# A change to a kernel

A Trainium2 kernel in Tile for eight cores. Each change is traced through the code before it is run; then its result is given, and at the end why.

## The inputs

From the reference program:

~~~python
kernel_name = 'mk_audio_tower_d1_tok_audfeat2048_r4_5bfe39'
~~~

The reference program's inputs, by name, type and shape, before any split over the cores:

~~~text
x: bfloat16 [64, 750, 1]
L0_tok_W: bfloat16 [512, 128]
L0_tok_b: bfloat16 [512]
L0_attn_Wq: bfloat16 [512, 512]
L0_attn_Wk: bfloat16 [512, 128]
L0_attn_Wv: bfloat16 [512, 128]
L0_attn_Wo: bfloat16 [512, 512]
L0_ffn_gate_w: bfloat16 [8, 512]
L0_ffn_gate_bias: bfloat16 [8]
L0_ffn_shared_gw: bfloat16 [1408, 512]
L0_ffn_shared_dw: bfloat16 [512, 704]
L0_ffn_up_w: bfloat16 [8, 704, 512]
L0_ffn_down_w: bfloat16 [8, 512, 352]
~~~

## The kernel

This version passes the check below.

~~~python
import numpy as np
import concourse.bass as bass
import concourse.tile as tile
from concourse import mybir
F32 = mybir.dt.float32
BF = mybir.dt.bfloat16
ACT = mybir.ActivationFunctionType
ALU = mybir.AluOpType
AX = mybir.AxisListType
CORES = ("core_a", "core_b", "hbm")
T = 80
NB = 8
NP = 10
C = 512
EPS = 1e-5
GROUPS = [list(range(8))]
HSC = 88
CH = [(0, 48), (48, 32)]
WARM = (28, 4, 4, 2, 6, 4, 5, 3, 12, 9)
SCALE = float(1.0 / np.sqrt(32.0))
def input_shard_spec():
    return {
        "x": (CORES, None, None),
        "L0_ffn_up_w": (CORES, None, None),
        "L0_ffn_down_w": (CORES, None, None),
    }
def _np_bf(a):
    import ml_dtypes
    return np.ascontiguousarray(a, dtype=np.float32).astype(ml_dtypes.bfloat16)
def _consts():
    ident = np.eye(128, dtype=np.float32)
    ones = np.ones((128, 128), np.float32)
    rot = np.zeros((128, 128), np.float32)
    for r in range(128):
        rot[r ^ 16, r] = 1.0
    negid = -np.eye(128, T, dtype=np.float32)
    b = np.arange(T) // NP
    mask = np.zeros((128, T), np.float32)
    mask[:T] = np.where(b[:, None] == b[None, :], 0.0, -1e30)
    rep = np.zeros((128, 4, 128), np.float32)
    for n in range(4):
        for g in range(4):
            for d in range(32):
                rep[32 * n + d, n, 32 * g + d] = 1.0
    cb = np.concatenate([ident, ones, rot], axis=1)
    ind = (np.arange(NB)[:, None] == b[None, :]).astype(np.float32)
    oi = np.ones((128, T), np.float32)
    oi[T:T + NB] = ind
    cb2 = np.concatenate([negid, mask, rep.reshape(128, 512), oi], axis=1)
    bm = np.tile(-1e30 * (1.0 - ind), (1, 16))
    freqs = 1.0 / 10000.0 ** (np.arange(0, 32, 2, dtype=np.float32) / 32)
    emb = np.outer(np.arange(NP, dtype=np.float32), freqs)
    cos = np.concatenate([np.cos(emb), np.cos(emb)], -1)
    sin = np.concatenate([-np.sin(emb), np.sin(emb)], -1)
    cosT = np.tile(np.tile(cos, (NB, 1)).T, (4, 1))
    sinT = np.tile(np.tile(sin, (NB, 1)).T, (4, 1))
    cf = np.concatenate([cosT, sinT], axis=1).astype(np.float32)
    sel = np.zeros((8, 8, 128), np.float32)
    for e in range(8):
        sel[e, e, :] = 1.0
    return cb, cb2, cf, sel, bm
def kernel(tc, ins, outs):
    nc = tc.nc
    with tc.sbuf_pool(name="sb", bufs=1) as sb, tc.psum_pool(name="ps", bufs=1) as ps:
        with tc.manual_schedule(
            engines={mybir.EngineType.PE, mybir.EngineType.Activation, mybir.EngineType.DVE}
        ):
            _body(tc, nc, sb, ps, ins, outs[0])
def _body(tc, nc, sb, ps, ins, out):
    x = ins["x"]
    tokW, tokb = ins["L0_tok_W"], ins["L0_tok_b"]
    Wq, Wk, Wv, Wo = (ins["L0_attn_W" + s] for s in "qkvo")
    gw, gb = ins["L0_ffn_gate_w"], ins["L0_ffn_gate_bias"]
    sgw, sdw = ins["L0_ffn_shared_gw"], ins["L0_ffn_shared_dw"]
    upw, dnw = ins["L0_ffn_up_w"], ins["L0_ffn_down_w"]
    cb_np, cb2_np, cf_np, sel_np, bm_np = _consts()
    cb_d = nc.inline_tensor(_np_bf(cb_np), name="const_bf")
    cb2_d = nc.inline_tensor(_np_bf(cb2_np), name="const_bf2")
    cf_d = nc.inline_tensor(cf_np, name="const_f32")
    bm_d = nc.inline_tensor(_np_bf(bm_np), name="const_bm")
    sel_d = nc.inline_tensor(_np_bf(sel_np), name="const_sel")
    mm = nc.tensor.matmul
    def B(i, shape, dt, name):
        return ps.tile(shape, dt, tag="B%d" % i, name=name)
    wz = sb.tile([128, 512], BF, name="wz")
    nc.vector.memset(wz[:], 0.0)
    wT = sb.tile([128, 1, C], BF, name="wT")
    nc.sync.dma_start_transpose(wT[:], tokW[:, :])
    wT = wT[:, 0, :]
    cb = sb.tile([128, 384], BF, name="cb")
    bt = sb.tile([1, C], BF, name="bt")
    nc.scalar.dma_start(out=bt[:], in_=tokb[:].rearrange("(o f) -> o f", o=1))
    nc.scalar.dma_start(out=cb[:, 0:128], in_=cb_d[:, 0:128])
    nc.scalar.dma_start(out=cb[:, 128:384], in_=cb_d[:, 128:384])
    ident, ones, rot = cb[:, 0:128], cb[:, 128:256], cb[:, 256:384]
    nc.scalar.preload_act_table_set("natural_log_exp_and_others")
    xt = sb.tile([T, 128], BF, name="xt")
    xf = x[:, :, :].flatten()
    xap = bass.AP(tensor=xf.tensor, offset=xf.offset, ap=[[750, NB], [64, NP], [1, 128]])
    nc.gpsimd.dma_start(out=xt[:], in_=xap)
    wk = sb.tile([128, 4, 128], BF, name="wk")
    nc.sync.dma_start(out=wk[:], in_=Wk[:, :].rearrange("(p k) f -> p k f", k=4))
    wq = sb.tile([128, 4, C], BF, name="wq")
    nc.sync.dma_start(out=wq[:], in_=Wq[:, :].rearrange("(p k) f -> p k f", k=4))
    cf = sb.tile([128, 160], F32, name="cf")
    nc.sync.dma_start(out=cf[:], in_=cf_d[:, :])
    cosT, sinT = cf[:, 0:T], cf[:, T:2 * T]
    cb2 = sb.tile([128, 752], BF, name="cb2")
    nc.sync.dma_start(out=cb2[:], in_=cb2_d[:, :])
    negid, mask, oi = cb2[:, 0:80], cb2[:, 80:160], cb2[:T + NB, 672:752]
    bd = sb.tile([T + NB, 4, 4, T], BF, name="bd")
    nc.sync.dma_start(out=bd[T:T + NB, :, :, :].rearrange("p g n t -> p (g n t)"), in_=bm_d[:, :])
    wv = sb.tile([128, 4, 128], BF, name="wv")
    nc.sync.dma_start(out=wv[:], in_=Wv[:, :].rearrange("(p k) f -> p k f", k=4))
    wo = sb.tile([128, 4, C], BF, name="wo")
    for n in range(4):
        nc.sync.dma_start(
            out=wo[32 * n:32 * n + 32, :, :],
            in_=Wo[128 * n:128 * n + 128, :].rearrange("(g d) c -> d g c", g=4),
        )
    gwn = sb.tile([8, C], BF, name="gwn")
    nc.gpsimd.dma_start(out=gwn[:], in_=gw[:, :])
    gbb = sb.tile([T, 8], BF, name="gbb")
    nc.gpsimd.dma_start(out=gbb[:], in_=gb[:].partition_broadcast(T))
    upT = sb.tile([128, 4, 704], BF, name="upT")
    nc.sync.dma_start_transpose(upT[:], upw[0, :, :])
    dT = sb.tile([128, 3, C], BF, name="dT")
    nc.sync.dma_start_transpose(dT[:, 0:2, :], dnw[0, :, 0:256])
    nc.sync.dma_start_transpose(dT[:, 2:3, :], dnw[0, :, 224:352])
    sgT = sb.tile([128, 4, 1408], BF, name="sgT")
    nc.sync.dma_start_transpose(sgT[:], sgw[:, :])
    pid = nc.sync.partition_id()
    sdn = sb.tile([128, 4, HSC], BF, name="sdn")
    nc.sync.dma_start(out=sdn[:], in_=sdw[:, :].rearrange("(m p) h -> p m h", m=4)[:, :, bass.ds(pid * HSC, HSC)])
    sel = sb.tile([8, 128], BF, name="sel")
    nc.sync.dma_start(out=sel[:], in_=sel_d[bass.ds(pid, 1), :, :].rearrange("o p f -> (o p) f"))
    nc.gpsimd.memset(dT[0:32, 2, :], 0.0)
    epst = sb.tile([128, 1], F32, name="epst")
    nc.gpsimd.memset(epst[:], EPS)
    io = sb.tile([T, 8], F32, name="io")
    nc.gpsimd.iota(io[:], pattern=[[1, 8]], base=0, channel_multiplier=0, allow_small_or_imprecise_dtypes=True)
    def heat(t, n, w=128):
        for _ in range(n):
            mm(t[:, 0:w], lhsT=wz[:, 0:128], rhs=wz[:, 0:w], start=True, stop=True)
    warm = B(0, [128, 512], F32, "warm")
    heat(warm, WARM[0])
    tp = B(1, [128, T], BF, "tp")
    nc.tensor.transpose(tp[:], xt[:], ident[:T, :T])
    junk = sb.tile([128, C], BF, name="junk")
    junk2 = sb.tile([1, C], BF, name="junk2")
    nmb = sb.tile([1, 1], F32, name="nmb")
    bc = sb.tile([1, C], BF, name="bc")
    nc.scalar.activation(junk2[:], bt[:], ACT.Identity, scale=-1.0 / C, accum_out=nmb[:])
    def centre(dst, src, nm):
        m_ = sb.tile([128, 1], F32, name="nm" + nm)
        nc.vector.tensor_scalar(junk[:], src, -1.0 / C, 0.0, op0=ALU.mult, op1=ALU.add, accum_out=m_[:])
        nc.vector.tensor_scalar(dst, src, m_[:], None, op0=ALU.add)
    wTc = sb.tile([128, C], BF, name="wTc")
    centre(wTc[:], wT, "w")
    xT = sb.tile([128, T], BF, name="xT")
    nc.vector.tensor_copy(xT[:], tp[:])
    nc.vector.tensor_scalar(bc[:], bt[:], nmb[:], None, op0=ALU.add)
    def embed(dst, w, bias, ms, last, step=False):
        def cols(t, m):
            return t.rearrange("p (q f) -> p f q", f=4)[:, m, :] if step else t[:, 128 * m:128 * m + 128]
        for i, m in enumerate(ms):
            mm(dst[:, i, :], lhsT=cols(bias, m), rhs=ones[0:1, :T], start=(i == 0), stop=False)
        for i, m in enumerate(ms):
            mm(dst[:, i, :], lhsT=cols(w, m), rhs=xT[:], start=False, stop=(last and i == len(ms) - 1))
    heat(warm, WARM[1])
    gwp = B(7, [128, 4, 8], BF, "gwp")
    for k in range(4):
        nc.tensor.transpose(gwp[:, k, :], gwn[:, 128 * k:128 * k + 128], ident[:8, :8])
    hp = [B(2 + i, [128, 2, T], F32, "hp%d" % i) for i in range(2)]
    for i in range(2):
        embed(hp[i], wTc[:], bc[:], (2 * i, 2 * i + 1), True, True)
    gwT = sb.tile([128, 4, 8], BF, name="gwT")
    nc.vector.tensor_copy(gwT[:], gwp[:])
    hc = sb.tile([128, 4, T], BF, name="hc")
    nc.vector.tensor_copy(hc[:, 0:2, :], hp[0][:])
    nc.scalar.copy(hc[:, 2:4, :], hp[1][:])
    heat(warm, WARM[2])
    kp = B(5, [128, T], F32, "kp")
    for k in range(4):
        mm(kp[:], lhsT=wk[:, k, :], rhs=hc[:, k, :], start=(k == 0), stop=(k == 3))
    sq = sb.tile([128, 4, T], BF, name="sq")
    nc.scalar.activation(sq[:, 0:2, :], hc[:, 0:2, :], ACT.Square)
    nc.vector.tensor_tensor(sq[:, 2:4, :], hc[:, 2:4, :], hc[:, 2:4, :], op=ALU.mult)
    kb = sb.tile([128, T], BF, name="kb")
    nc.vector.tensor_copy(kb[:], kp[:])
    ss = B(7, [128, T], F32, "ss")
    for k in range(4):
        mm(ss[:], lhsT=ones, rhs=sq[:, k, :], start=(k == 0), stop=(k == 3))
    kr = B(6, [128, T], F32, "kr")
    mm(kr[:], lhsT=rot, rhs=kb[:], start=True, stop=True)
    rb = sb.tile([128, T], F32, name="rb")
    nc.scalar.activation(rb[:], ss[:], ACT.Ln, scale=1.0 / C, bias=epst[:])
    nc.scalar.activation(rb[:], rb[:], ACT.Exp, scale=-0.5)
    qp = B(4, [128, 4, T], F32, "qp")
    heat(warm, WARM[3])
    for n in range(4):
        for k in range(4):
            mm(qp[:, n, :], lhsT=wq[:, k, 128 * n:128 * n + 128], rhs=hc[:, k, :],
               start=(n == 0 and k == 0), stop=(n == 3 and k == 3))
    qb = sb.tile([128, 4, T], BF, name="qb")
    nc.scalar.copy(qb[:], qp[:])
    cs_ = sb.tile([128, 2, T], BF, name="cs_")
    nc.vector.tensor_tensor(cs_[:, 0, :], cosT, rb[:], op=ALU.mult)
    nc.vector.tensor_tensor(cs_[:, 1, :], sinT, rb[:], op=ALU.mult)
    kt = sb.tile([128, 3, T], BF, name="kt")
    nc.vector.tensor_tensor(kt[:, 0, :], kb[:], cs_[:, 0, :], op=ALU.mult)
    nc.vector.tensor_tensor(kt[:, 1, :], kr[:], cs_[:, 1, :], op=ALU.mult)
    nc.vector.tensor_tensor(kt[:, 2, :], kt[:, 0, :], kt[:, 1, :], op=ALU.add)
    heat(warm, WARM[4])
    qr = B(5, [128, 4, T], F32, "qr")
    mm(qr[:], lhsT=rot, rhs=qb[:], start=True, stop=True)
    krp = B(6, [128, 4, T], F32, "krp")
    for n in range(4):
        mm(krp[:, n, :], lhsT=cb2[:, 160 + 128 * n:288 + 128 * n], rhs=kt[:, 2, :], start=(n == 0), stop=(n == 3))
    sc1 = B(7, [T, 1], F32, "sc1")
    for k in range(4):
        mm(sc1[:], lhsT=sq[:, k, :], rhs=ones[:, 0:1], start=(k == 0), stop=(k == 3))
    heat(warm, WARM[5])
    maskb = mask[:T].unsqueeze(1).to_broadcast([T, 4, T])
    S = [B(i, [T, 4, T], F32, "S%d" % i) for i in range(4)]
    for g in range(4):
        mm(S[g][:], lhsT=ident[:T, :T], rhs=maskb, start=True, stop=False)
    kT = sb.tile([128, 4, T], BF, name="kT")
    nc.scalar.copy(kT[:], krp[:])
    q1 = sb.tile([128, 4, T], BF, name="q1")
    q2 = sb.tile([128, 4, T], BF, name="q2")
    qT = sb.tile([128, 4, T], BF, name="qT")
    nc.vector.tensor_tensor(q1[:], qb[:], cs_[:, 0:1, :].to_broadcast([128, 4, T]), op=ALU.mult)
    nc.vector.tensor_tensor(q2[:], qr[:], cs_[:, 1:2, :].to_broadcast([128, 4, T]), op=ALU.mult)
    nc.vector.tensor_tensor(qT[:], q1[:], q2[:], op=ALU.add)
    rc = sb.tile([T, 1], F32, name="rc")
    nc.scalar.activation(rc[:], sc1[:], ACT.Ln, scale=1.0 / C, bias=epst[:T])
    nc.scalar.activation(rc[:], rc[:], ACT.Exp, scale=-0.5)
    for n in range(4):
        for g in range(4):
            r = slice(32 * g, 32 * g + 32)
            mm(S[g][:, n, :], lhsT=qT[r, n, :], rhs=kT[r, n, :], start=False, stop=(n == 3))
    vp = B(7, [T, 128], F32, "vp")
    for k in range(4):
        mm(vp[:], lhsT=hc[:, k, :], rhs=wv[:, k, :], start=(k == 0), stop=(k == 3))
    v = sb.tile([T, 128], BF, name="v")
    nc.scalar.activation(v[:], vp[:], ACT.Copy, scale=rc[:])
    ST = [B((4, 5, 6, 7)[g], [T, 4, T], F32, "ST%d" % g) for g in range(4)]
    for n in range(4):
        for g in range(4):
            r = slice(32 * g, 32 * g + 32)
            mm(ST[g][:, n, :], lhsT=kT[r, n, :], rhs=qT[r, n, :], start=(n == 0), stop=False)
    negb = negid[:T].unsqueeze(1).to_broadcast([T, 4, T])
    mx = [sb.tile([T, 4], BF, name="mx%d" % g) for g in range(4)]
    def row_max(g):
        nc.vector.reduce_max(mx[g][:], S[g][:], axis=AX.X)
    def diag(g, eng):
        eng.tensor_tensor(bd[:T, g, :, :], negb, mx[g][:].unsqueeze(2).to_broadcast([T, 4, T]), op=ALU.mult)
    row_max(0)
    diag(0, nc.gpsimd)
    row_max(1)
    row_max(2)
    diag(1, nc.vector)
    diag(2, nc.gpsimd)
    row_max(3)
    diag(3, nc.vector)
    woc = sb.tile([128, 4, C], BF, name="woc")
    for g in range(4):
        centre(woc[:, g, :], wo[:, g, :], "o%d" % g)
    z_ps = B(0, [128, 4, T], F32, "z_ps")
    y_ps = B(1, [128, 4, T], F32, "y_ps")
    h2 = [B(2 + i, [128, 2, T], F32, "h2%d" % i) for i in range(2)]
    pT = sb.tile([T, 4, 4, T], BF, name="pT")
    rz = sb.tile([128, 4, T], F32, name="rz")
    yT = sb.tile([128, 4, T], BF, name="yT")
    def probs(g):
        mm(ST[g][:], lhsT=oi, rhs=bd[:, g, :, :], start=False, stop=True)
        nc.scalar.activation(pT[:, g, :, :], ST[g][:], ACT.Exp, scale=SCALE)
    def values(gs):
        for n in range(4):
            rows = slice(32 * n, 32 * n + 32)
            mm(z_ps[rows, gs, :], lhsT=ones[:T, 0:32], rhs=pT[:, gs, n, :], start=True, stop=True)
        for n in range(4):
            rows = slice(32 * n, 32 * n + 32)
            mm(y_ps[rows, gs, :], lhsT=v[:, rows], rhs=pT[:, gs, n, :], start=True, stop=True)
    def normalise(gs):
        nc.scalar.activation(rz[:, gs, :], z_ps[:, gs, :], ACT.Ln)
        nc.scalar.activation(rz[:, gs, :], rz[:, gs, :], ACT.Exp, scale=-1.0)
    def heat3(t, n):
        for _ in range(n):
            mm(t[:], lhsT=wz[:, 0:128], rhs=wz[:, 0:t.shape[1] * t.shape[2]].rearrange("p (a b) -> p a b", a=t.shape[1]), start=True, stop=True)
    lo, hi = slice(0, 2), slice(2, 4)
    heat3(z_ps, WARM[6])
    probs(0)
    for i in range(2):
        embed(h2[i], wTc[:], bc[:], (2 * i, 2 * i + 1), False)
    probs(1)
    heat3(z_ps, WARM[7])
    probs(2)
    values(lo)
    probs(3)
    normalise(lo)
    sp = B(4, [128, 4, T], F32, "sp")
    embed(sp, wT, bt[:], range(4), False)
    values(hi)
    normalise(hi)
    ss2 = B(5, [128, T], F32, "ss2")
    heat(ss2, WARM[8], T)
    nc.vector.tensor_tensor(yT[:, lo, :], y_ps[:, lo, :], rz[:, lo, :], op=ALU.mult)
    nc.vector.tensor_tensor(yT[:, hi, :], y_ps[:, hi, :], rz[:, hi, :], op=ALU.mult)
    sq2 = sb.tile([128, 4, T], BF, name="sq2")
    for m in range(4):
        for g in range(4):
            mm(h2[m // 2][:, m % 2, :], lhsT=woc[:, g, 128 * m:128 * m + 128], rhs=yT[:, g, :],
               start=False, stop=(g == 3 and m % 2 == 1))
        if m % 2:
            nc.scalar.activation(sq2[:, m - 1:m + 1, :], h2[m // 2][:], ACT.Square)
    for m in range(2):
        for g in range(4):
            mm(sp[:, m, :], lhsT=wo[:, g, 128 * m:128 * m + 128], rhs=yT[:, g, :], start=False, stop=False)
    for k in range(4):
        mm(ss2[:], lhsT=ones, rhs=sq2[:, k, :], start=(k == 0), stop=(k == 3))
    rb2 = sb.tile([128, T], F32, name="rb2")
    nc.scalar.activation(rb2[:], ss2[:], ACT.Ln, scale=1.0 / C, bias=epst[:])
    nc.scalar.activation(rb2[:], rb2[:], ACT.Exp, scale=-0.5)
    for m in range(2, 4):
        for g in range(4):
            mm(sp[:, m, :], lhsT=wo[:, g, 128 * m:128 * m + 128], rhs=yT[:, g, :], start=False, stop=(g == 3 and m == 3))
    hot = B(7, [128, 512], F32, "hot")
    heat(hot, WARM[9])
    xg, ot, rcv, fsb, ev = [], [], [], [], []
    mine = sb.tile([128, T // 16, 4, 16], BF, name="mine")
    for c, (c0, tn) in enumerate(CH):
        xg.append(sb.tile([128, 8, 4 * tn], BF, name="xg%d" % c))
        ot.append(sb.tile([128, 8, 4, tn], BF, name="ot%d" % c))
        rcv.append(sb.tile([128, 8, 4 * tn], BF, name="rcv%d" % c))
        fsb.append(sb.tile([tn, C], BF, name="fsb%d" % c))
        ev.append(sb.tile([tn, 8, C], BF, name="ev%d" % c))
    wm = sb.tile([8, T], BF, name="wm")
    shr = sb.tile([HSC, 8, T], BF, name="shr")
    wg = sb.tile([8, 8, T], BF, name="wg")
    nch = len(CH)
    idf = sb.tile([8, 8], F32, name="idf")
    nc.vector.tensor_copy(idf[:], ident[:8, :8])
    base = sb.tile([128, 4, T], F32, name="base")
    with tc.collective(
        replica_groups=GROUPS,
        shared_outs=[t[:] for t in xg + rcv + ev + [wg, shr]],
        sems=3 * nch + 2,
    ) as cc:
        for c, (c0, tn) in enumerate(CH):
            us = slice(c0 // 16, (c0 + tn) // 16)
            for i in range(2):
                nc.vector.tensor_tensor(
                    mine[:, us, 2 * i:2 * i + 2, :].rearrange("p u k t -> p k u t"),
                    h2[i][:, :, c0:c0 + tn].rearrange("p k (u t) -> p k u t", t=16),
                    rb2[:, c0:c0 + tn].rearrange("p (u t) -> p u t", t=16).unsqueeze(1).to_broadcast([128, 2, tn // 16, 16]),
                    op=ALU.mult,
                )
            inc = cc.remote_dma_broadcast_einops(
                xg[c][:], mine[:, us, :, :].rearrange("p u k t -> p (u k t)"), remote_sem=cc.sems[c],
                repeat="R p f -> S p R f",
            )
            cc.wait_inc(cc.sems[c], inc, acquire=[xg[c][:]])
        lp = B(5, [8, T], F32, "lp")
        for k in range(4):
            mm(lp[:], lhsT=gwT[:, k, :], rhs=mine[:, :, k, :], start=(k == 0), stop=(k == 3))
        lT = sb.tile([8, T], F32, name="lT")
        nc.scalar.activation(lT[:], lp[:], ACT.Exp, scale=-1.0)
        nc.scalar.preload_act_table_set("silu_and_others")
        lq = B(5, [T, 8], F32, "lq")
        nc.tensor.transpose(lq[:], lT[:], idf[:])
        shh = sb.tile([HSC, 8, T], BF, name="shh")
        sgs = sb.tile([HSC, 8, T], BF, name="sgs")
        for q, (bg, bu) in enumerate(((6, 2), (7, 3))):
            pg, pu = B(bg, [HSC, 4, T], F32, "pg"), B(bu, [HSC, 4, T], F32, "pu")
            for dst, o0 in ((pg, 704), (pu, 0)):
                for i in range(4):
                    o = o0 + HSC * (4 * q + i)
                    for k in range(4):
                        mm(dst[:, i, :], lhsT=sgT[:, k, o:o + HSC], rhs=mine[:, :, k, :], start=(k == 0), stop=(k == 3))
            h = slice(4 * q, 4 * q + 4)
            nc.scalar.activation(sgs[:, h, :], pg[:], ACT.Silu)
            if q == 0:
                sc = sb.tile([T, 8], F32, name="sc")
                nc.vector.tensor_scalar_add(sc[:], lq[:], 1.0)
                nc.vector.reciprocal(sc[:], sc[:])
                sl = sb.tile([T, 8], F32, name="sl")
                nc.vector.tensor_tensor(sl[:], sc[:], gbb[:], op=ALU.add)
                m8 = sb.tile([T, 8], F32, name="m8")
                i8 = sb.tile([T, 8], mybir.dt.uint32, name="i8")
                nc.vector.max(m8[:], sl[:])
                nc.vector.max_index(i8[:], m8[:], sl[:])
            nc.vector.tensor_tensor(shh[:, h, :], pu[:], sgs[:, h, :], op=ALU.mult)
        fi = sb.tile([T, 2], F32, name="fi")
        nc.vector.tensor_copy(fi[:], i8[:, 0:2])
        w1 = sb.tile([T, 8], F32, name="w1")
        w2 = sb.tile([T, 8], F32, name="w2")
        sm = sb.tile([T, 1], F32, name="sm")
        nc.vector.scalar_tensor_tensor(w1[:], io[:], fi[:, 0:1], sc[:], op0=ALU.is_equal, op1=ALU.mult)
        nc.vector.scalar_tensor_tensor(w2[:], io[:], fi[:, 1:2], sc[:], op0=ALU.is_equal, op1=ALU.mult)
        nc.vector.scalar_tensor_tensor(w1[:], w1[:], 1.0, w2[:], op0=ALU.mult, op1=ALU.add, accum_out=sm[:])
        nc.vector.reciprocal(sm[:], sm[:])
        wb = sb.tile([T, 8], BF, name="wb")
        nc.vector.tensor_scalar_mul(wb[:], w1[:], sm[:])
        sinc = cc.remote_dma_broadcast_einops(
            shr[:], shh[:], remote_sem=cc.sems[3 * nch + 1], rearrange="R p S f -> S p R f"
        )
        cc.wait_inc(cc.sems[3 * nch + 1], sinc, acquire=[shr[:]])
        sdp = B(6, [HSC, C], BF, "sdp")
        dl = sb.tile([HSC, C], BF, name="dl")
        for m in range(4):
            nc.tensor.transpose(sdp[:, 128 * m:128 * m + 128], sdn[:, m, :], ident)
        nc.scalar.copy(dl[:], sdp[:])
        hs = {}
        def send_weights():
            wtp = B(5, [8, T], BF, "wtp")
            nc.tensor.transpose(wtp[:], wb[:], ident[:T, :T])
            nc.vector.tensor_copy(wm[:], wtp[:])
            winc = cc.remote_dma_broadcast_einops(wg[:], wm[:], remote_sem=cc.sems[3 * nch], repeat="R p f -> S p R f")
            cc.wait_inc(cc.sems[3 * nch], winc, acquire=[wg[:]])
        nb = [0]
        TILES = [0, 128, 224]
        def ffn_up(c, j):
            c0, tn = CH[c]
            o = TILES[j]
            xr = xg[c][:].rearrange("p r (u k t) -> p (r u) k t", k=4, t=16)
            b = nb[0] % 2
            nb[0] += 1
            gp = B((0, 2)[b], [128, 8 * tn], F32, "gp")
            g3 = gp[:].rearrange("p (q t) -> p q t", t=16)
            sg = sb.tile([128, 8 * tn], BF, name="sg%d_%d" % (c, j))
            hh = sb.tile([128, 8 * tn], BF, name="hh%d_%d" % (c, j))
            hs.setdefault(c, {})[j] = hh
            up = B((1, 3)[b], [128, 8 * tn], F32, "up")
            u3 = up[:].rearrange("p (q t) -> p q t", t=16)
            for k in range(4):
                mm(g3, lhsT=upT[:, k, o:o + 128], rhs=xr[:, :, k, :], start=(k == 0), stop=(k == 3))
            for k in range(4):
                mm(u3, lhsT=upT[:, k, 352 + o:480 + o], rhs=xr[:, :, k, :], start=(k == 0), stop=(k == 3))
            nc.scalar.activation(sg[:], gp[:], ACT.Silu)
            if c in wbc:
                weigh(sg, c, j)
            else:
                late.setdefault(c, []).append(j)
            nc.vector.tensor_tensor(hh[:], up[:], sg[:], op=ALU.mult)
        def weigh(h, c, j):
            nc.vector.tensor_tensor(h[:], h[:], wbc[c][:].rearrange("p r t -> p (r t)"), op=ALU.mult)
        def scale(c):
            for j in late.pop(c, []):
                weigh(hs[c][j], c, j)
        wbc, late = {}, {}
        def route(c):
            c0, tn = CH[c]
            wps = B(5, [128, 8, tn], F32, "wps")
            mm(wps[:], lhsT=sel[:], rhs=wg[:, :, c0:c0 + tn], start=True, stop=True)
            wbc[c] = sb.tile([128, 8, tn], BF, name="wbc%d" % c)
            nc.scalar.copy(wbc[c][:], wps[:])
        nd = [0]
        def ffn_down(c, m, banks=(6, 7)):
            c0, tn = CH[c]
            dp = B(banks[nd[0] % len(banks)], [128, 8, tn], F32, "dp")
            nd[0] += 1
            dpf = dp[:].rearrange("p r t -> p (r t)")
            cs = slice(128 * m, 128 * m + 128)
            mm(dp[:], lhsT=dl[:, cs], rhs=shr[:, :, c0:c0 + tn], start=True, stop=False)
            for j in range(3):
                mm(dpf, lhsT=dT[:, j, cs], rhs=hs[c][j][:], start=False, stop=(j == 2))
            if m % 2:
                nc.vector.tensor_copy(ot[c][:, :, m, :], dp[:])
            else:
                nc.scalar.copy(ot[c][:, :, m, :], dp[:])
        def send(c):
            inc = cc.remote_dma_broadcast_einops(
                rcv[c][:], ot[c][:].rearrange("p r k t -> p r (k t)"), remote_sem=cc.sems[nch + c],
                rearrange="R p S f -> S p R f",
            )
            cc.wait_inc(cc.sems[nch + c], inc, acquire=[rcv[c][:]])
        def finish(c):
            c0, tn = CH[c]
            es = B(4, [128, 4 * tn], F32, "es")
            for r in range(8):
                mm(es[:], lhsT=ident, rhs=rcv[c][:, r, :], start=(r == 0), stop=(r == 7))
            ssb = sb.tile([128, 4, tn], BF, name="ssb%d" % c)
            nc.vector.tensor_tensor(ssb[:], es[:].rearrange("p (k t) -> p k t", k=4), base[:, :, c0:c0 + tn], op=ALU.add)
            fp = [B(b, [tn, 256], BF, "fp") for b in (5, 4)]
            for m in range(4):
                nc.tensor.transpose(fp[m // 2][:, 128 * (m % 2):128 * (m % 2) + 128], ssb[:, m, :], ident)
            nc.scalar.copy(fsb[c][:, 0:256], fp[0][:])
            nc.vector.tensor_copy(fsb[c][:, 256:512], fp[1][:])
            inc = cc.remote_dma_broadcast_einops(
                ev[c][:], fsb[c][:], remote_sem=cc.sems[2 * nch + c], repeat="R p f -> S p R f"
            )
            cc.wait_inc(cc.sems[2 * nch + c], inc, acquire=[ev[c][:]])
            nc.sync.dma_start(
                out=out[:, :, :].rearrange("(r b) n f -> (b n) r f", r=8)[c0:c0 + tn], in_=ev[c][:]
            )
        def rest():
            nc.scalar.copy(base[:], sp[:])
        ffn_up(0, 0)
        ffn_up(0, 1)
        send_weights()
        ffn_up(0, 2)
        rest()
        route(0)
        ffn_up(1, 0)
        route(1)
        scale(0)
        ffn_up(1, 1)
        scale(1)
        ffn_down(0, 0)
        ffn_up(1, 2)
        ffn_down(0, 1)
        ffn_down(0, 2)
        ffn_down(0, 3)
        send(0)
        ffn_down(1, 0, (6, 7, 0, 1))
        ffn_down(1, 1, (6, 7, 0, 1))
        ffn_down(1, 2, (6, 7, 0, 1))
        ffn_down(1, 3, (6, 7, 0, 1))
        send(1)
        finish(0)
        finish(1)
~~~

## The check

Each version is built for the chip and then run in the instruction-level simulator with its race detector on. The run must end, and the outputs must be finite and agree with the reference within bounds. A version can fail by a data race, a semaphore race, a deadlock, NaN or inf, wrong values, a read of memory that it has not written, or a refusal by the build. The simulator fills memory that was never written with NaN and refuses most reads of bytes that still belong to an earlier tile. Tile gives a tile its slot at its first write; tiles of one tag take their slots in the order in which the code first writes them, while other ready work may be reordered; a deadlock over slots is found when the kernel is built.

## Change 1, to the kernel above

~~~diff
--- before.py
+++ after.py
@@ -14,9 +14,10 @@
 C = 512
 EPS = 1e-5
 GROUPS = [list(range(8))]
-HSC = 88
+HSW = 124
+HSO = 116
 CH = [(0, 48), (48, 32)]
-WARM = (28, 4, 4, 2, 6, 4, 5, 3, 12, 9)
+WARM = (25, 4, 4, 2, 2, 2, 0, 0, 10, 9)
 SCALE = float(1.0 / np.sqrt(32.0))
 def input_shard_spec():
     return {
@@ -87,13 +88,12 @@
     wT = sb.tile([128, 1, C], BF, name="wT")
     nc.sync.dma_start_transpose(wT[:], tokW[:, :])
     wT = wT[:, 0, :]
-    cb = sb.tile([128, 384], BF, name="cb")
     bt = sb.tile([1, C], BF, name="bt")
     nc.scalar.dma_start(out=bt[:], in_=tokb[:].rearrange("(o f) -> o f", o=1))
-    nc.scalar.dma_start(out=cb[:, 0:128], in_=cb_d[:, 0:128])
-    nc.scalar.dma_start(out=cb[:, 128:384], in_=cb_d[:, 128:384])
+    nc.scalar.preload_act_table_set("natural_log_exp_and_others")
+    cb = sb.tile([128, 384], BF, name="cb")
+    nc.sync.dma_start(out=cb[:], in_=cb_d[:, :])
     ident, ones, rot = cb[:, 0:128], cb[:, 128:256], cb[:, 256:384]
-    nc.scalar.preload_act_table_set("natural_log_exp_and_others")
     xt = sb.tile([T, 128], BF, name="xt")
     xf = x[:, :, :].flatten()
     xap = bass.AP(tensor=xf.tensor, offset=xf.offset, ap=[[750, NB], [64, NP], [1, 128]])
@@ -109,32 +109,32 @@
     nc.sync.dma_start(out=cb2[:], in_=cb2_d[:, :])
     negid, mask, oi = cb2[:, 0:80], cb2[:, 80:160], cb2[:T + NB, 672:752]
     bd = sb.tile([T + NB, 4, 4, T], BF, name="bd")
-    nc.sync.dma_start(out=bd[T:T + NB, :, :, :].rearrange("p g n t -> p (g n t)"), in_=bm_d[:, :])
     wv = sb.tile([128, 4, 128], BF, name="wv")
     nc.sync.dma_start(out=wv[:], in_=Wv[:, :].rearrange("(p k) f -> p k f", k=4))
     wo = sb.tile([128, 4, C], BF, name="wo")
-    for n in range(4):
-        nc.sync.dma_start(
-            out=wo[32 * n:32 * n + 32, :, :],
-            in_=Wo[128 * n:128 * n + 128, :].rearrange("(g d) c -> d g c", g=4),
-        )
+    nc.sync.dma_start(out=wo[:], in_=Wo[:, :].rearrange("(n g d) c -> n d g c", n=4, g=4))
     gwn = sb.tile([8, C], BF, name="gwn")
     nc.gpsimd.dma_start(out=gwn[:], in_=gw[:, :])
     gbb = sb.tile([T, 8], BF, name="gbb")
     nc.gpsimd.dma_start(out=gbb[:], in_=gb[:].partition_broadcast(T))
+    nc.gpsimd.dma_start(out=bd[T:T + NB, :, :, :].rearrange("p g n t -> p (g n t)"), in_=bm_d[:, :])
+    sgT = sb.tile([128, 4, 1408], BF, name="sgT")
+    nc.sync.dma_start_transpose(sgT[:], sgw[:, :])
     upT = sb.tile([128, 4, 704], BF, name="upT")
     nc.sync.dma_start_transpose(upT[:], upw[0, :, :])
-    dT = sb.tile([128, 3, C], BF, name="dT")
-    nc.sync.dma_start_transpose(dT[:, 0:2, :], dnw[0, :, 0:256])
-    nc.sync.dma_start_transpose(dT[:, 2:3, :], dnw[0, :, 224:352])
-    sgT = sb.tile([128, 4, 1408], BF, name="sgT")
-    nc.sync.dma_start_transpose(sgT[:], sgw[:, :])
+    dT = sb.tile([128, 2, C], BF, name="dT")
+    nc.sync.dma_start_transpose(dT[:], dnw[0, :, 0:256])
+    dn3 = sb.tile([128, 4, 96], BF, name="dn3")
+    nc.sync.dma_start(out=dn3[:], in_=dnw[0, :, 256:352].rearrange("(m p) h -> p m h", m=4))
     pid = nc.sync.partition_id()
-    sdn = sb.tile([128, 4, HSC], BF, name="sdn")
-    nc.sync.dma_start(out=sdn[:], in_=sdw[:, :].rearrange("(m p) h -> p m h", m=4)[:, :, bass.ds(pid * HSC, HSC)])
+    sdn = sb.tile([128, 4, HSW], BF, name="sdn")
+    nc.sync.dma_start(
+        out=sdn[:], in_=sdw[:, :].rearrange("(m p) h -> p m h", m=4)[:, :, bass.ds((pid % 6) * HSO, HSW)]
+    )
     sel = sb.tile([8, 128], BF, name="sel")
     nc.sync.dma_start(out=sel[:], in_=sel_d[bass.ds(pid, 1), :, :].rearrange("o p f -> (o p) f"))
-    nc.gpsimd.memset(dT[0:32, 2, :], 0.0)
+    shh = sb.tile([HSW, 8, T], BF, name="shh")
+    nc.gpsimd.memset(shh[:], 0.0)
     epst = sb.tile([128, 1], F32, name="epst")
     nc.gpsimd.memset(epst[:], EPS)
     io = sb.tile([T, 8], F32, name="io")
@@ -211,7 +211,13 @@
     nc.vector.tensor_tensor(kt[:, 0, :], kb[:], cs_[:, 0, :], op=ALU.mult)
     nc.vector.tensor_tensor(kt[:, 1, :], kr[:], cs_[:, 1, :], op=ALU.mult)
     nc.vector.tensor_tensor(kt[:, 2, :], kt[:, 0, :], kt[:, 1, :], op=ALU.add)
-    heat(warm, WARM[4])
+    maskb = mask[:T].unsqueeze(1).to_broadcast([T, 4, T])
+    S = {}
+    def score_mask(g):
+        S[g] = B(g, [T, 4, T], F32, "S%d" % g)
+        mm(S[g][:], lhsT=ident[:T, :T], rhs=maskb, start=True, stop=False)
+    score_mask(1)
+    score_mask(2)
     qr = B(5, [128, 4, T], F32, "qr")
     mm(qr[:], lhsT=rot, rhs=qb[:], start=True, stop=True)
     krp = B(6, [128, 4, T], F32, "krp")
@@ -220,11 +226,8 @@
     sc1 = B(7, [T, 1], F32, "sc1")
     for k in range(4):
         mm(sc1[:], lhsT=sq[:, k, :], rhs=ones[:, 0:1], start=(k == 0), stop=(k == 3))
-    heat(warm, WARM[5])
-    maskb = mask[:T].unsqueeze(1).to_broadcast([T, 4, T])
-    S = [B(i, [T, 4, T], F32, "S%d" % i) for i in range(4)]
-    for g in range(4):
-        mm(S[g][:], lhsT=ident[:T, :T], rhs=maskb, start=True, stop=False)
+    score_mask(3)
+    score_mask(0)
     kT = sb.tile([128, 4, T], BF, name="kT")
     nc.scalar.copy(kT[:], krp[:])
     q1 = sb.tile([128, 4, T], BF, name="q1")
@@ -256,6 +259,12 @@
         nc.vector.reduce_max(mx[g][:], S[g][:], axis=AX.X)
     def diag(g, eng):
         eng.tensor_tensor(bd[:T, g, :, :], negb, mx[g][:].unsqueeze(2).to_broadcast([T, 4, T]), op=ALU.mult)
+    woc = sb.tile([128, 4, C], BF, name="woc")
+    wom = sb.tile([128, 4], F32, name="wom")
+    junk3 = sb.tile([128, C], BF, name="junk3")
+    for g in range(1, 4):
+        nc.scalar.activation(junk3[:], wo[:, g, :], ACT.Identity, scale=-1.0 / C, accum_out=wom[:, g:g + 1])
+    centre(woc[:, 0, :], wo[:, 0, :], "o0")
     row_max(0)
     diag(0, nc.gpsimd)
     row_max(1)
@@ -264,9 +273,8 @@
     diag(2, nc.gpsimd)
     row_max(3)
     diag(3, nc.vector)
-    woc = sb.tile([128, 4, C], BF, name="woc")
-    for g in range(4):
-        centre(woc[:, g, :], wo[:, g, :], "o%d" % g)
+    for g in range(1, 4):
+        nc.vector.tensor_scalar(woc[:, g, :], wo[:, g, :], wom[:, g:g + 1], None, op0=ALU.add)
     z_ps = B(0, [128, 4, T], F32, "z_ps")
     y_ps = B(1, [128, 4, T], F32, "y_ps")
     h2 = [B(2 + i, [128, 2, T], F32, "h2%d" % i) for i in range(2)]
@@ -290,15 +298,15 @@
         for _ in range(n):
             mm(t[:], lhsT=wz[:, 0:128], rhs=wz[:, 0:t.shape[1] * t.shape[2]].rearrange("p (a b) -> p a b", a=t.shape[1]), start=True, stop=True)
     lo, hi = slice(0, 2), slice(2, 4)
-    heat3(z_ps, WARM[6])
+    heat3(z_ps, WARM[4])
     probs(0)
-    for i in range(2):
-        embed(h2[i], wTc[:], bc[:], (2 * i, 2 * i + 1), False)
     probs(1)
-    heat3(z_ps, WARM[7])
+    embed(h2[0], wTc[:], bc[:], (0, 1), False)
     probs(2)
     values(lo)
+    heat3(h2[1], WARM[5])
     probs(3)
+    embed(h2[1], wTc[:], bc[:], (2, 3), False)
     normalise(lo)
     sp = B(4, [128, 4, T], F32, "sp")
     embed(sp, wT, bt[:], range(4), False)
@@ -309,10 +317,13 @@
     nc.vector.tensor_tensor(yT[:, lo, :], y_ps[:, lo, :], rz[:, lo, :], op=ALU.mult)
     nc.vector.tensor_tensor(yT[:, hi, :], y_ps[:, hi, :], rz[:, hi, :], op=ALU.mult)
     sq2 = sb.tile([128, 4, T], BF, name="sq2")
+    def out_proj(dst, i, w, m, gs, stop):
+        for g in gs:
+            mm(dst[:, i, :], lhsT=w[:, g, 128 * m:128 * m + 128], rhs=yT[:, g, :], start=False, stop=(stop and g == gs[-1]))
     for m in range(4):
-        for g in range(4):
-            mm(h2[m // 2][:, m % 2, :], lhsT=woc[:, g, 128 * m:128 * m + 128], rhs=yT[:, g, :],
-               start=False, stop=(g == 3 and m % 2 == 1))
+        out_proj(h2[m // 2], m % 2, woc, m, (0, 1), False)
+    for m in range(4):
+        out_proj(h2[m // 2], m % 2, woc, m, (2, 3), m % 2 == 1)
         if m % 2:
             nc.scalar.activation(sq2[:, m - 1:m + 1, :], h2[m // 2][:], ACT.Square)
     for m in range(2):
@@ -337,7 +348,7 @@
         fsb.append(sb.tile([tn, C], BF, name="fsb%d" % c))
         ev.append(sb.tile([tn, 8, C], BF, name="ev%d" % c))
     wm = sb.tile([8, T], BF, name="wm")
-    shr = sb.tile([HSC, 8, T], BF, name="shr")
+    shr = sb.tile([HSW, 8, T], BF, name="shr")
     wg = sb.tile([8, 8, T], BF, name="wg")
     nch = len(CH)
     idf = sb.tile([8, 8], F32, name="idf")
@@ -368,30 +379,26 @@
         lT = sb.tile([8, T], F32, name="lT")
         nc.scalar.activation(lT[:], lp[:], ACT.Exp, scale=-1.0)
         nc.scalar.preload_act_table_set("silu_and_others")
-        lq = B(5, [T, 8], F32, "lq")
-        nc.tensor.transpose(lq[:], lT[:], idf[:])
-        shh = sb.tile([HSC, 8, T], BF, name="shh")
-        sgs = sb.tile([HSC, 8, T], BF, name="sgs")
-        for q, (bg, bu) in enumerate(((6, 2), (7, 3))):
-            pg, pu = B(bg, [HSC, 4, T], F32, "pg"), B(bu, [HSC, 4, T], F32, "pu")
-            for dst, o0 in ((pg, 704), (pu, 0)):
-                for i in range(4):
-                    o = o0 + HSC * (4 * q + i)
-                    for k in range(4):
-                        mm(dst[:, i, :], lhsT=sgT[:, k, o:o + HSC], rhs=mine[:, :, k, :], start=(k == 0), stop=(k == 3))
-            h = slice(4 * q, 4 * q + 4)
-            nc.scalar.activation(sgs[:, h, :], pg[:], ACT.Silu)
-            if q == 0:
-                sc = sb.tile([T, 8], F32, name="sc")
-                nc.vector.tensor_scalar_add(sc[:], lq[:], 1.0)
-                nc.vector.reciprocal(sc[:], sc[:])
-                sl = sb.tile([T, 8], F32, name="sl")
-                nc.vector.tensor_tensor(sl[:], sc[:], gbb[:], op=ALU.add)
-                m8 = sb.tile([T, 8], F32, name="m8")
-                i8 = sb.tile([T, 8], mybir.dt.uint32, name="i8")
-                nc.vector.max(m8[:], sl[:])
-                nc.vector.max_index(i8[:], m8[:], sl[:])
-            nc.vector.tensor_tensor(shh[:, h, :], pu[:], sgs[:, h, :], op=ALU.mult)
+        sgs = sb.tile([HSW, 6, T], BF, name="sgs")
+        pg, pu = B(6, [HSW, 6, T], F32, "pg"), B(2, [HSW, 6, T], F32, "pu")
+        for dst, o0 in ((pg, 704), (pu, 0)):
+            for i in range(6):
+                o = o0 + HSO * i
+                for k in range(4):
+                    mm(dst[:, i, :], lhsT=sgT[:, k, o:o + HSW], rhs=mine[:, :, k, :], start=(k == 0), stop=(k == 3))
+                if dst is pg and i == 0:
+                    lq = B(5, [T, 8], F32, "lq")
+                    nc.tensor.transpose(lq[:], lT[:], idf[:])
+        nc.scalar.activation(sgs[:], pg[:], ACT.Silu)
+        sc = sb.tile([T, 8], F32, name="sc")
+        nc.vector.tensor_scalar_add(sc[:], lq[:], 1.0)
+        nc.vector.reciprocal(sc[:], sc[:])
+        sl = sb.tile([T, 8], F32, name="sl")
+        nc.vector.tensor_tensor(sl[:], sc[:], gbb[:], op=ALU.add)
+        m8 = sb.tile([T, 8], F32, name="m8")
+        i8 = sb.tile([T, 8], mybir.dt.uint32, name="i8")
+        nc.vector.max(m8[:], sl[:])
+        nc.vector.max_index(i8[:], m8[:], sl[:])
         fi = sb.tile([T, 2], F32, name="fi")
         nc.vector.tensor_copy(fi[:], i8[:, 0:2])
         w1 = sb.tile([T, 8], F32, name="w1")
@@ -403,15 +410,20 @@
         nc.vector.reciprocal(sm[:], sm[:])
         wb = sb.tile([T, 8], BF, name="wb")
         nc.vector.tensor_scalar_mul(wb[:], w1[:], sm[:])
+        nc.vector.tensor_tensor(shh[0:HSO, 0:5, :], pu[0:HSO, 0:5, :], sgs[0:HSO, 0:5, :], op=ALU.mult)
+        nc.vector.tensor_tensor(shh[:, 5, :], pu[:, 5, :], sgs[:, 5, :], op=ALU.mult)
         sinc = cc.remote_dma_broadcast_einops(
             shr[:], shh[:], remote_sem=cc.sems[3 * nch + 1], rearrange="R p S f -> S p R f"
         )
         cc.wait_inc(cc.sems[3 * nch + 1], sinc, acquire=[shr[:]])
-        sdp = B(6, [HSC, C], BF, "sdp")
-        dl = sb.tile([HSC, C], BF, name="dl")
+        sdp = B(7, [HSW, C], BF, "sdp")
+        dl = sb.tile([HSW, C], BF, name="dl")
+        d3p = B(3, [96, C], BF, "d3p")
+        d3 = sb.tile([96, C], BF, name="d3")
         for m in range(4):
             nc.tensor.transpose(sdp[:, 128 * m:128 * m + 128], sdn[:, m, :], ident)
-        nc.scalar.copy(dl[:], sdp[:])
+        for m in range(4):
+            nc.tensor.transpose(d3p[:, 128 * m:128 * m + 128], dn3[:, m, :], ident)
         hs = {}
         def send_weights():
             wtp = B(5, [8, T], BF, "wtp")
@@ -420,24 +432,24 @@
             winc = cc.remote_dma_broadcast_einops(wg[:], wm[:], remote_sem=cc.sems[3 * nch], repeat="R p f -> S p R f")
             cc.wait_inc(cc.sems[3 * nch], winc, acquire=[wg[:]])
         nb = [0]
-        TILES = [0, 128, 224]
+        TILES = [(0, 128), (128, 128), (256, 96)]
         def ffn_up(c, j):
             c0, tn = CH[c]
-            o = TILES[j]
+            o, w = TILES[j]
             xr = xg[c][:].rearrange("p r (u k t) -> p (r u) k t", k=4, t=16)
             b = nb[0] % 2
             nb[0] += 1
-            gp = B((0, 2)[b], [128, 8 * tn], F32, "gp")
+            gp = B((0, 2)[b], [w, 8 * tn], F32, "gp")
             g3 = gp[:].rearrange("p (q t) -> p q t", t=16)
-            sg = sb.tile([128, 8 * tn], BF, name="sg%d_%d" % (c, j))
-            hh = sb.tile([128, 8 * tn], BF, name="hh%d_%d" % (c, j))
+            sg = sb.tile([w, 8 * tn], BF, name="sg%d_%d" % (c, j))
+            hh = sb.tile([w, 8 * tn], BF, name="hh%d_%d" % (c, j))
             hs.setdefault(c, {})[j] = hh
-            up = B((1, 3)[b], [128, 8 * tn], F32, "up")
+            up = B((1, 3)[b], [w, 8 * tn], F32, "up")
             u3 = up[:].rearrange("p (q t) -> p q t", t=16)
             for k in range(4):
-                mm(g3, lhsT=upT[:, k, o:o + 128], rhs=xr[:, :, k, :], start=(k == 0), stop=(k == 3))
+                mm(g3, lhsT=upT[:, k, o:o + w], rhs=xr[:, :, k, :], start=(k == 0), stop=(k == 3))
             for k in range(4):
-                mm(u3, lhsT=upT[:, k, 352 + o:480 + o], rhs=xr[:, :, k, :], start=(k == 0), stop=(k == 3))
+                mm(u3, lhsT=upT[:, k, 352 + o:352 + o + w], rhs=xr[:, :, k, :], start=(k == 0), stop=(k == 3))
             nc.scalar.activation(sg[:], gp[:], ACT.Silu)
             if c in wbc:
                 weigh(sg, c, j)
@@ -445,7 +457,8 @@
                 late.setdefault(c, []).append(j)
             nc.vector.tensor_tensor(hh[:], up[:], sg[:], op=ALU.mult)
         def weigh(h, c, j):
-            nc.vector.tensor_tensor(h[:], h[:], wbc[c][:].rearrange("p r t -> p (r t)"), op=ALU.mult)
+            r = slice(0, TILES[j][1])
+            nc.vector.tensor_tensor(h[:], h[:], wbc[c][r].rearrange("p r t -> p (r t)"), op=ALU.mult)
         def scale(c):
             for j in late.pop(c, []):
                 weigh(hs[c][j], c, j)
@@ -465,7 +478,7 @@
             cs = slice(128 * m, 128 * m + 128)
             mm(dp[:], lhsT=dl[:, cs], rhs=shr[:, :, c0:c0 + tn], start=True, stop=False)
             for j in range(3):
-                mm(dpf, lhsT=dT[:, j, cs], rhs=hs[c][j][:], start=False, stop=(j == 2))
+                mm(dpf, lhsT=(d3[:, cs] if j == 2 else dT[:, j, cs]), rhs=hs[c][j][:], start=False, stop=(j == 2))
             if m % 2:
                 nc.vector.tensor_copy(ot[c][:, :, m, :], dp[:])
             else:
@@ -496,17 +509,19 @@
                 out=out[:, :, :].rearrange("(r b) n f -> (b n) r f", r=8)[c0:c0 + tn], in_=ev[c][:]
             )
         def rest():
+            nc.scalar.copy(dl[:], sdp[:])
+            nc.vector.tensor_copy(d3[:], d3p[:])
             nc.scalar.copy(base[:], sp[:])
         ffn_up(0, 0)
         ffn_up(0, 1)
+        rest()
         send_weights()
         ffn_up(0, 2)
-        rest()
+        ffn_up(1, 0)
+        ffn_up(1, 1)
         route(0)
-        ffn_up(1, 0)
         route(1)
         scale(0)
-        ffn_up(1, 1)
         scale(1)
         ffn_down(0, 0)
         ffn_up(1, 2)
~~~

### Trace

1. Hunks in order.
 - Constants: HSC=88 becomes HSW=124 and HSO=116; WARM changes.
 - Loads: `cb` is one sync DMA; the `bd` tail moves to the gpsimd queue; `wo` is one DMA; `sgT` moves before `upT`; `dT` shrinks to two blocks; new `dn3` [128,4,96]; `sdn` is 124 wide at `(pid % 6) * HSO`; `shh` is allocated early with a gpsimd memset.
 - Score masks: S1 and S2 precede `qr`, S3 and S0 follow `sc1` (B0 to B3).
 - `woc`: means for g=1..3 go to ACT through `wom` and `junk3`.
 - Attention: `embed` of h2[0] and h2[1] is moved, and `heat3(h2[1], ...)` is added.
 - `out_proj` splits the sums over g.
 - Shared FFN: one pg on B6 and one pu on B2, six slices each; `lq` sits between slices.
 - `sdp` moves to B7, new `d3p` takes B3; their copies move into `rest()`.
 - `ffn_up` takes widths 128, 128, 96; `weigh` slices partitions; `ffn_down` uses `d3`.
 - Tail: `rest()` now follows `ffn_up(0, 1)`; the routes move later.

2. Shared split. Slices start at 0, 116, ..., 580, and 580+124=704, so gate columns end at 1408 and up columns at 704. The first five slices keep rows 0 to 115 through `shh[0:HSO, 0:5, :]`; the sixth keeps all 124. Is anything left unwritten or counted twice? `nc.gpsimd.memset(shh[:], 0.0)` gives zeros for rows 116 to 123 and for slots 6 and 7. Cores 6 and 7 load the weights of cores 0 and 1 but receive zero activations. The `sdn` index reaches at most 580+124=704, in bounds. The arithmetic closes.

3. pg and pu. Each is 6*80*4=1920 bytes, inside one 2 KiB bank. Each slice runs k=0..3 to its end before the next slice's start=True. The Trainium skill's PSUM page says the starting matmul clears bits over the bank, not data, so finished slices survive. `lq` on B5 waits for ACT's read of `lp`, which needs only matmuls issued earlier.

4. `wo` load. The destination is (128,4,512), the source (4,32,4,512). With n,d merged, partition 32n+d receives Wo row 128n+32g+d at slot g, as the old loop did. The ranks differ. The `xt` load has a (8,10,128) source and an (80,128) destination, so a split leading dim is an existing form here; how the builder balances this one is not printed. It stays a small doubt, not a finding.

5. Early masks. S1 takes B1 after `tp`, whose reader `xT` is long issued. S2 takes B2 after hp0, read for `hc`. S3 takes B3 after hp1. S0 takes B0 after `warm`, whose last use is now `heat(warm, WARM[3])`. Each old reader precedes the new writer, so no cycle.

6. `woc`. ACT writes `wom[:, g:g+1]` for g=1, 2, 3 before any DVE read of those columns, and column 0 is never read because g=0 uses `centre`. The Identity scale of -1/C with fp32 accumulation gives the negative mean, the quantity `centre` adds. Closed.

7. h2[1]. `heat3` writes 160 columns with start=True, then `embed` starts at i=0 with start=True and clears the bits again, so i=1 overwrites. S3 must be released first; `row_max(3)` and `diag(3, ...)` need no later PE work. `out_proj` adds g=0,1 and then g=2,3 into those bits, and Square follows the last add. Values are unchanged.

8. `d3p`. `d3p = B(3, [96, C], BF, "d3p")` is first written by
 `nc.tensor.transpose(d3p[:, 128 * m:128 * m + 128], dn3[:, m, :], ident)`.
 Its previous holder, h2[1], was read by Square and by the `mine` products, all earlier. Shapes: [128,96] in, [96,128] out, bf16 on both sides. So the tile gets its slot. Who releases it? Its only reader is `nc.vector.tensor_copy(d3[:], d3p[:])` in `rest()`.

9. Tail banks by hand. `nb` starts at 0.
 - `ffn_up(0, 0)`: b=0, gp on B0, up on B1. Old holders z_ps and y_ps are fully read.
 - `ffn_up(0, 1)`: b=1, gp on `(0, 2)[1]`=B2, up on `(1, 3)[1]`=B3.
 - `rest()`: ACT copies `dl`, DVE copies `d3`, ACT copies `base`.
 gp on B2 follows pu, whose DVE readers are the `shh` products, issued earlier, so that one proceeds. up of (0,1) on B3 follows `d3p`, and the pool has `bufs=1`.

10. Does the B3 hand-over close? PE's first matmul into up(0,1) needs B3, hence the end of the `d3` copy. That copy is on DVE. The preceding DVE instruction in code order is `nc.vector.tensor_tensor(hh[:], up[:], sg[:], op=ALU.mult)` of `ffn_up(0, 1)`, since neither `weigh` nor `scale` has run. It reads up(0,1), which PE has not written. So up(0,1) waits for the `d3` copy, the `d3` copy stands behind hh(0,1) on DVE, and hh(0,1) waits for up(0,1).

11. Can the `d3` copy go ahead of hh(0,1)? The kernel opens `tc.manual_schedule` with `engines={mybir.EngineType.PE, mybir.EngineType.Activation, mybir.EngineType.DVE}`. DVE is named, so its order is the written one; the body of that call is not printed, but its name and argument leave little else. The Trainium skill gives VectorE a strict FIFO queue, so the chip would not lift the copy either. Swapping `d3p` and up in B3 is also barred, since tiles of a tag are first written in code order. The cycle is met on every schedule with that DVE order.

12. Does `sdp` have the same fault? It sits on B7, whose next holder is a `dp` in `ffn_down(0, 1)`, after `rest()`. `dl` is on ACT behind Silu of (0,1), which reads gp on B2 and is free to run. Only B3 closes on itself. In the earlier code pu(q=1) on B3 was read before `ffn_up(0, 1)`, and no `d3p` existed.

13. Remaining places. `weigh` with `wbc[c][r]` matches 96 rows for j=2. `ffn_down` uses K=96 for j=2 on both operands. `route` follows `send_weights`, and chunk 0's three tiles and chunk 1's first two wait in `late` until `scale`. These hold.

14. Weighing. The slot cycle on B3 is determined by the printed order and is found while the kernel is built, before any value could matter. The `wo` rank difference and `pid % 6` are lesser doubts about the builder. The forecast is a deadlock: PE at up(0,1), DVE at hh(0,1), with the `d3` copy behind it. The chance of passing rests on `manual_schedule` allowing DVE to reorder.

Verdict before the run: it deadlocks (chance of passing: 5 in 100).

### Result

The version deadlocked.

~~~text
concourse.bass_interp.DeadlockException: Deadlock detected!
Tile up_629 (needed by I-634, InstMatmult from kernel.py::452) is waiting for a slot of tag 'B3' of pool 'ps' (bufs=1); all of that tag's slots are held by d3p_602.
If the tiles on a line above must be live at the same time, raise bufs= for their tag or give some of them another tag.
Core 0, ins I-635, InstMatmult from kernel.py::452 deadlocked waiting for instruction I-634, InstMatmult from kernel.py::452 to start in instruction I-635
Core 0, ins I-636, InstMatmult from kernel.py::452 deadlocked waiting for instruction I-635, InstMatmult from kernel.py::452 to start in instruction I-636
Core 0, ins I-639, InstTensorTensor from kernel.py::458 deadlocked waiting for instruction I-637, InstMatmult from kernel.py::452 to complete in instruction I-639
Core 0, ins I-641, InstTensorCopy from kernel.py::513 deadlocked waiting for instruction I-639, InstTensorTensor from kernel.py::458 to start in instruction I-641
Core 0, ins I-644, InstMatmult from kernel.py::430 deadlocked waiting for instruction I-637, InstMatmult from kernel.py::452 to start in instruction I-644
Core 0, ins I-645, InstTensorCopy from kernel.py::431 deadlocked waiting for instruction I-644, InstMatmult from kernel.py::430 to complete in instruction I-645
Core 0, ins I-645, InstTensorCopy from kernel.py::431 deadlocked waiting for instruction I-641, InstTensorCopy from kernel.py::513 to start in instruction I-645
Core 0, ins I-646, InstRemoteDMABroadcastHostgenTriggerAnt from kernel.py::432 deadlocked waiting for instruction I-645, InstTensorCopy from kernel.py::431 to complete in instruction I-646
Core 0, ins I-647, InstRemoteWaitInc from kernel.py::433 deadlocked waiting for instruction I
~~~

## Trying a fix

Steps 9 to 11 found it. I-634 opens up_629 and wants B3, held by d3p_602. Its reader I-641, the d3 copy, waits on DVE for I-639, the hh product, which needs I-637. The repair can put that copy before the product; placed directly behind the d3p transposes, it depends only on earlier work.

~~~diff
--- before.py
+++ after.py
@@ -425,4 +425,5 @@
         for m in range(4):
             nc.tensor.transpose(d3p[:, 128 * m:128 * m + 128], dn3[:, m, :], ident)
+        nc.vector.tensor_copy(d3[:], d3p[:])
         hs = {}
         def send_weights():
@@ -511,5 +512,4 @@
         def rest():
             nc.scalar.copy(dl[:], sdp[:])
-            nc.vector.tensor_copy(d3[:], d3p[:])
             nc.scalar.copy(base[:], sp[:])
         ffn_up(0, 0)
~~~

The d3 copy now precedes both hh products on DVE and needs only the transposes, so B3 is free before up of (0, 1) wants it. No tile or byte is added. The dl copy may stay in rest(), because B7 is wanted again only in ffn_down(0, 1), and base is the last read of sp before es takes B4. The remaining risk is a fault the deadlock hid, in a race or in values; the recounted slices and banks show none. Chance of passing: 90 in 100.

The patched version was refused by the build.

~~~text
ValueError: Unable to balance aps with more than 3 dims for APs wo_124 and L0_attn_Wo with shapes [128, 4, 1, 512] and [4, 32, 4, 512]; aps [[2048, 128], [512, 4], [1, 1], [1, 512]] and [[65536, 4], [512, 32], [16384, 4], [1, 512]]
Generated at kernel.py:115
ant_traceback:   File "test.py", line 546, in test_kernel
_ret = kernel(tc, ins, outs)
File "kernel.py", line 69, in kernel
_body(tc, nc, sb, ps, ins, outs[0])
File "kernel.py", line 115, in _body
nc.sync.dma_start(out=wo[:], in_=Wo[:, :].rearrange("(n g d) c -> n d g c", n=4, g=4))
I-125:  SP DMACopy wait:S[DMAHW0_88]>=16 out=[sym_ap(wo_124)] in=[sym_ap(L0_attn_Wo)] queue=qSPDynamicHW mode=Copy oob_is_err=True cce_op=AluOpType.bypass single_packet=False ant_dge_precooked=False  update:S[DMAHW0_88]+=16 layer=timed_kernel
~~~

### A second try, on top of the first

The deadlock over B3 is no longer reported; a fault that it hid now shows. Line 115 loads all of `wo` in one DMA. The source is [4, 32, 4, 512] with steps 65536, 512, 16384 and 1. Merging n with d would need 65536 to equal 32 * 512 = 16384, and merging d with g would need 512 to equal 4 * 16384, so four dims remain. The builder balances at most three. Step 4 left this as a doubt; its comparison with the `xt` load misses that `xt` has three dims in all. The change set it off by folding the loop over n into the pattern. The repair must give each DMA at most three dims. The former loop fixes n, leaves [32, 4, 512], and is known to build. `dn3` and `sdn` have three dims already.

~~~diff
--- before.py
+++ after.py
@@ -113,5 +113,9 @@
     nc.sync.dma_start(out=wv[:], in_=Wv[:, :].rearrange("(p k) f -> p k f", k=4))
     wo = sb.tile([128, 4, C], BF, name="wo")
-    nc.sync.dma_start(out=wo[:], in_=Wo[:, :].rearrange("(n g d) c -> n d g c", n=4, g=4))
+    for n in range(4):
+        nc.sync.dma_start(
+            out=wo[32 * n:32 * n + 32, :, :],
+            in_=Wo[128 * n:128 * n + 128, :].rearrange("(g d) c -> d g c", g=4),
+        )
     gwn = sb.tile([8, C], BF, name="gwn")
     nc.gpsimd.dma_start(out=gwn[:], in_=gw[:, :])
~~~

Each of the four loads has the three-dim pattern that the passing kernel used, and together they write partitions 0 to 127 of `wo` once, with the same rows. Slots and the order on PE, Activation and DVE are untouched, so the B3 repair stands. What remains is a later refusal, chiefly over the `pid % 6` offset of `sdn`, or a race or wrong value not yet reached. Offsets end at 580 + 124 = 704, which is in bounds. Chance of passing: 88 in 100.

The patched version passed the check.

The run confirms that both faults are gone for the check: the B3 order and the four-dim `wo` load; it was not run on a chip. The patch cures both. It gives up the single `wo` DMA and the place of the `d3` copy in `rest()`; the split over six cores and the later `dl` copy stay. By the code, calling `rest()` before `ffn_up(0, 1)` would also free B3; that was not run.

## Why change 1 failed

Two rules decide the case. On a single-slot tag, the read that frees the slot may not stand, on an in-order engine, behind work that needs the tag's next tile; DVE keeps its written order here, since `tc.manual_schedule` names it, and the deadlock message agrees. Before the change no `d3p` existed: B3's last holder, `pu`, was read by the `shh` products ahead of `ffn_up(0, 1)`.

The build's refusal gives the second rule: a DMA's access patterns, once balanced against each other, may have at most three dims. The old loop kept to it by fixing n in each of four loads.

On a chip. The build stops while the instructions are being ordered, so no program exists and nothing reaches a chip.

The trace in hindsight. The forecast of a deadlock was right, and steps 9 to 11 decided it. Step 11 leaned on the unprinted body of `manual_schedule`; the message bears that order out.

Recounted: 580+124=704, 704+704=1408, 6*80*4=1920, 2*80=160, and three tiles of chunk 0 plus two of chunk 1 in `late`.

Step 4 saw the changed ranks of the one-DMA `wo` load but took the `xt` load, which has only three dims, for the same form; it left them as a small doubt, which step 14 repeated. After the deadlock was cured, the build refused that load, so the doubt was a second fault; counting the dims that cannot be merged would have shown four. The `pid % 6` doubt is settled for the check, since the patched version keeps the expression and passes.

To carry over. When a PSUM evacuation is moved later, or a new tile is put on a shared single-slot tag, list what stands before that copy on its in-order engine; none of it may need the tag's next tile. When a loop of DMAs is folded into one, count the dims that the steps do not let merge.
